# A change to a kernel

A Trainium2 kernel in raw Bass. Each change is traced through the code before it is run; then its result is given, and at the end why.

## The inputs

From the reference program:

~~~python
kernel_name = 'mk_conv_attn_hybrid_d2_conv_nchw512_r4_dbc99f'
~~~

The reference program's inputs, by name, type and shape:

~~~text
x: float32 [16, 128, 28, 28]
L0_conv_dw_w: float32 [128, 1, 3, 3]
L0_conv_dw_b: float32 [128]
L0_conv_bn1_g: float32 [128]
L0_conv_bn1_b: float32 [128]
L0_conv_bn1_m: float32 [128]
L0_conv_bn1_v: float32 [128]
L0_conv_pw_w: float32 [128, 128, 1, 1]
L0_conv_pw_b: float32 [128]
L0_conv_bn2_g: float32 [128]
L0_conv_bn2_b: float32 [128]
L0_conv_bn2_m: float32 [128]
L0_conv_bn2_v: float32 [128]
L1_attn_Wq: float32 [128, 128]
L1_attn_Wk: float32 [128, 128]
L1_attn_Wv: float32 [128, 128]
L1_ffn_Wr: float32 [128, 8]
L1_ffn_W1: float32 [8, 128, 512]
L1_ffn_b1: float32 [8, 512]
L1_ffn_W2: float32 [8, 512, 128]
L1_ffn_b2: float32 [8, 128]
~~~

## The kernel

This version passes the check below. Parts that the changes do not touch are left out, as marked.

~~~python
from contextlib import ExitStack
import concourse.bass as bass
from concourse import mybir
F32 = mybir.dt.float32
F16 = mybir.dt.float16
BF16 = mybir.dt.bfloat16
I32 = mybir.dt.int32
U32 = mybir.dt.uint32
ALU = mybir.AluOpType
ACT = mybir.ActivationFunctionType
AX = mybir.AxisListType
P = 128
IMAGES, SIDE = 16, 28
L = SIDE * SIDE
HALF = L // 2
TOKENS = IMAGES * L
TT, NT = 112, 7
PAD = SIDE + 2
TAPS = 9
PARTS, GROUP_CHANNELS = 4, 32
PLANE = PAD * PAD
EPS = 1e-5
BELOW_QK = 0.25 - 2.0 ** -26
GROUP = 4
DW_THRESH, PW_THRESH = 4.0, 0.001
V_THRESH = 0.3
E, HID = 8, 512
FC = HID // P
WSCALE = 64.0
TILE = 256
REGION = TOKENS + TILE
TILES = (2 * TOKENS + E * (TILE - 1)) // TILE
LEAST_TILES = 2 * TOKENS // TILE
XROWS = E * REGION + (TILES - LEAST_TILES + 1) * TILE
ROW = 2 * P + 6
FULL = L // P
REST = L - FULL * P
REST_AT = {10: (0, 8), 12: (8, 13), 15: (13, 16)}
SKIP = 1.0e6
MAXT = TOKENS // TILE + 1
BANK = 512
DEEP = 4
EARLY_IMAGES = 13
EARLY = -(-(2 * EARLY_IMAGES * L - E * (TILE - 1)) // TILE)
LATE = TILES - EARLY
HELD = IMAGES - 1
assert REST_AT[EARLY_IMAGES - 1][1] == EARLY_IMAGES and FULL == NT - 1
# ... lines 48 to 57 stand in the diff
TAKE = 16
STORE_DEEP = STORE_BATCHES * DEEP
HELD_AT = (0,)
LATE_TABLES_AT = 14
LATE_PARTS = 6
PADS_AT = 30
POOL_CONSTS, FIRST_CONSTS = 30, 5
W_LOADS = 16
GELU_HALF = FC // 2
WEIGHTS_AT = {1: (0, 1, 2, 3), 2: (4, 5), 3: (6, 7)}
FIRST_WEIGHTS = 4
HIGH_AT = {2: (0, 1, 2, 3), 3: (4, 5), 4: (6, 7)}
HIGH_OF = {n: k for k, ns in HIGH_AT.items() for n in ns}
LOADS_AT = {0: (0, 1, 2, 3), 1: (4, 5), 2: (6, 7)}
SPARE_AT = 4
CHANNEL_PARAMETERS = ("dw_b", "pw_b", "bn1_g", "bn1_b", "bn1_m", "bn1_v", "bn2_g", "bn2_b", "bn2_m", "bn2_v")
GN = 2 * NT
LOGITS = NT * P
NORMS = 2 * NT + 1
STEPS = IMAGES + 3
OVER_FIRST = (IMAGES * L - 2 * E * HID) // L
assert max(WEIGHTS_AT) < OVER_FIRST + 3 < 10
LOOP_FROM, LOOP_TO = 10, IMAGES - 2
SUM_PARTS = 7
DVE_STEPS = {"x": 4, "norm": 7, "z": 15}
def build(nc, a, out):
    xs16 = nc.dram_tensor("dispatched_rows", (XROWS, ROW), F16, kind="Internal").ap()
    xs = xs16.bitcast(U32)
    ys = nc.dram_tensor("expert_rows", (2 * TOKENS, P), F32, kind="Internal").ap()
    planes = nc.dram_tensor("conv_planes", (2, 2, P, PLANE), F16, kind="Internal").ap()
    x_img = a["x"].rearrange("b c h w -> b c (h w)")
    out_img = out.rearrange("b c h w -> b c (h w)")
    with ExitStack() as ctx:
# ... lines 91 to 99 left out
        before = sb("before", [P, P], BF16)
        table_warm = sb("table_warm", [P, 1], F32)
        ones = sb("ones", [P, P], BF16)
        causal = sb("causal", [P, TT], BF16)
# ... lines 104 to 119 left out
        xb_x1 = sb("xb_x1", [P, 4 * L], F32)
        xb = xb_x1[:, 0:2 * L].rearrange("p (u l) -> p u l", u=2)
        x1 = xb_x1[:, 2 * L:4 * L].rearrange("p (u l) -> p u l", u=2)
        pad_words = PLANE + PARTS * PLANE
        conv_y = sb("conv_y", [P, pad_words + 3 * L], F32)
# ... lines 125 to 128 left out
        xn64 = conv_y[:, pad_words:pad_words + L]
        h1 = conv_y[:, pad_words + L:pad_words + 2 * L]
        h2 = conv_y[:, pad_words + 2 * L:pad_words + 3 * L]
# ... lines 132 to 147 left out
        xn = part(NT * P)[0:TT, :].rearrange("p (t c) -> p t c", t=NT)
        xt = part(L)
        xf = part(NT * P).rearrange("p (t c) -> p t c", t=NT)
        sq = part(L // 2).bitcast(BF16)
        sk = part(L // 2).bitcast(BF16)
        sv = part(NT * P // 2)[0:TT, :].bitcast(BF16)
        seen_g = sb("seen_g", [P, NT * (L + TT)], BF16)
        seen = seen_g[0:TT, :]
        t2 = part(2 * L).rearrange("p (u l) -> p u l", u=2)
        t2_all = sb("t2_all", [P, IMAGES * L], F32)
        staged = t2_all[:, IMAGES * L - 2 * E * HID:IMAGES * L].rearrange("p (n e h) -> p n e h", n=2, e=E)
# ... lines 159 to 169 left out
        rests = sb("rests", [P, IMAGES * REST], F32)
# ... lines 171 to 175 left out
        over = tbig[:, 1, 0:E * MAXT].rearrange("p (e m) -> p e m", e=E)
        upto = sb("upto", [P, 2 * E, 2 * E], F32)
        region_step = sb("region_step", [P, 2 * E], F32)
        late = sb("late", [P, 5, 2 * E + 1], F32)
        early_base = sb("early_base", [P, E], F32)
        used = sb("used", [P, E + 1], F32)
        tcol = sb("tcol", [P, 4, TILES], F32)
        tile_no = sb("tile_no", [P, TILES], F32)
        tile_row = sb("tile_row", [P, TILES], I32)
        tile_expert = sb("tile_expert", [P, TILES], F32)
        tile_w = sb("tile_w", [P, TILES], I32)
        pad_at = sb("pad_at", [P, E], I32)
        pad_rows = sb("pad_rows", [P, 2, ROW], F16)
        fld = sb("fld", [P, 2, DEEP, 2, 3], F32)
        xrt = sb("xrt", [P, DEEP, 2, TILE], F16)
        ghl = xb_x1[:, 0:2 * FC * TILE].bitcast(F16).rearrange("p (u h k) -> p u h k", u=2, h=2)
        y = conv_y[:, 0:STORE_DEEP * 2 * P].rearrange("p (u s c) -> p u s c", u=STORE_DEEP, s=2)
        mine = sb("mine", [P, 2, DEEP, 2], F32)
        arg = sb("arg", [P, 2, DEEP, 2], F32)
        tanh = sb("tanh", [P, 2, DEEP, 2], F32)
        share = sb("share", [P, 2, DEEP, 2], F32)
        dest = sb("dest", [P, STORE_BATCHES, DEEP, 2], I32)
        w1_place = w1[:, :, :].rearrange("p n c -> p (n c)").bitcast(F32)
        w2_place = w2[:, :, :].rearrange("p n c -> p (n c)").bitcast(F32)
        fetched = p1_area[0:TT, :].rearrange("p (u t k d) -> p u t k d", u=FETCHED, t=NT, k=2)
        behind_y = conv_y[0:TT, STORE_DEEP * 2 * P:STORE_DEEP * 2 * P + 2 * NT * P].rearrange("p (t k d) -> p t k d", t=NT, k=2)
# ... lines 202 to 207 stand in the diff
            "x_loaded_0", "x_loaded_1", "again_0", "again_1", "gstat_ready", "gmean_ready", "gvar_ready", "xn_ready", "xhi_ready", "xlo_ready", "high_out", "plane_out", "stacked_0", "stacked_1", "tile_gate", "plane_gate", "conv_ready",
            "h1_ready", "pwm_ready", "pw_ready", "h2_ready", "x1_ready",
            "stats1_ready", "stats2_ready", "var_ready", "root_ready", "norm_ready",
            "t1_ready", "xn1_ready", "xnt_ready", "xt_ready",
            "q_ready", "k_ready", "v_ready", "sq_ready", "sk_ready", "sv_ready",
            "score_ready", "seen_ready", "tri_ready", "att_ready", "t2_ready", "t2_kept_0", "t2_kept_1",
            "t2t_ready", "logit_read", "xn2_ready", "hi_ready", "lo_ready", "chosen_ready", "rank_ready", "rank_read",
            "rows_ready", "sent_0", "sent_1", "gates", "staged_0", "staged_1", "staged_2", "staged_3", "w_mean", "w_centred", "b1_loaded_2", "b1_loaded_3", "b1_loaded_4", "w_hi_ready", "w_lo_ready",
            "numbers", "tokens_ready", "dve_w", "dve_x", "dve_norm", "dve_z", "dve_tab", "dve_b",
            "dve_early", "early_kept", "tables_early", "tables_late", "pad_ready", "padded",
# ... lines 218 to 224 stand in the diff
            if b < FETCHED:
                return fetched[:, b]
# ... lines 227 to 234 stand in the diff
        PAIRS = IMAGES // 2
        def some(value):
            return not (isinstance(value, int) and value <= 0)
        class Step:
            def __init__(self, k, j, u, held=False):
                self.k, self.j, self.u, self.held = k, j, u, held
            def image(self, d):
                if isinstance(self.k, int) and not 0 <= self.k - d < IMAGES:
                    return None
                if isinstance(self.k, int) and self.held != (d == 4 and self.k - d >= HELD):
                    return None
                return self.k - d, self.j + (self.u - d) // 2, (self.u - d) % 2
            def normed(self):
                return self.image(0) or self.image(2) or self.image(4)
        def held_step(i):
            return Step(i + 4, (i + 4) // 2, i % 2, held=True)
        def steps(eng, body, end=STEPS):
            for k in range(LOOP_FROM):
                body(Step(k, k // 2, k % 2))
            with eng.Fori(LOOP_FROM // 2, LOOP_TO // 2) as j:
                body(Step(2 * j, j, 0))
                body(Step(2 * j + 1, j, 1))
            for k in range(LOOP_TO, end):
                body(Step(k, k // 2, k % 2))
        def chunks(i):
# ... lines 260 to 270 left out
        def table(engine, entries, t, count, most):
            if isinstance(t, int):
                count = min(count, TILES - t)
# ... lines 274 to 278 left out
        def store_uses(b, tiles=TILES):
            return sum(1 for t in range(tiles) if t // DEEP % STORE_BATCHES == b)
# ... lines 281 to 283 left out
        def sum_pair(i):
            return pa if i < COMBINED else psum[(i - COMBINED) % SUM_DEEP]
# ... lines 286 to 290 left out
        def _(sp):
# ... lines 292 to 308 left out
            spare = TILES - LEAST_TILES + 1
# ... lines 310 to 317 left out
            def stack_high(i, j, u):
                if some(64 * j):
                    gate(f"stacked_{u}", 64 * j)
                if some(i - 1):
# ... lines 322 to 336 left out
            def body(step):
# ... lines 338 to 340 left out
                if step.image(3):
# ... lines 342 to 345 left out
                    sp.dma_start(t2_all[:, bass.ds(i * L, L)], t2[:, u, :]).then_inc(S[f"t2_kept_{u}"], 16)
                    sp.dma_start(rests[:, bass.ds(i * REST, REST)], t2[:, u, FULL * P:L]).then_inc(S[f"t2_kept_{u}"], 16)
                    if not isinstance(i, int) or i + 2 < IMAGES:
# ... lines 349 to 352 left out
                if step.image(0) and (not isinstance(step.k, int) or step.k + 2 < IMAGES):
# ... lines 354 to 357 left out
                    sp.wait_ge(S["w_mean"], n + 1)
                    sp.dma_start(staged[P - 1:P, 0, n, :], a["L1_ffn_b1"][n:n + 1]).then_inc(S[f"b1_loaded_{HIGH_OF[n]}"], 16)
                if isinstance(step.k, int):
                    for n in LOADS_AT.get(step.k, ()):
                        stage_weights(n)
                    if step.k == SPARE_AT:
                        pad_spare_tiles()
            steps(sp, body, STEPS - 1)
            sp.wait_ge(S["b2_split"], 2)
            sp.dma_start(b2[0:1, :], b2_tmp[:, 0, :]).then_inc(S["b2_moved"], 16)
            sp.dma_start(b2[1:2, :], b2_tmp[:, 1, :]).then_inc(S["b2_moved"], 16)
            tiles_at = {}
            def take_rows(t):
                count = min(DEEP, TILES - t)
                tiles_at.update(zip(range(t, t + count), table(mybir.EngineType.SP, tile_row, t, count, XROWS - TILE)))
            def load_tile(t):
                q, half = batch_of(t)
                slot = t % DEEP
                if some(2 * (t - DEEP + 1)):
                    sp.wait_ge(S["h_ready"], 2 * (t - DEEP + 1))
                sp.dma_start_transpose(xrt[:, slot, :, :], xs16[bass.ds(tiles_at[t], TILE), 0:2 * P]).then_inc(S[f"xrt_loaded_{slot}"], 16)
                if slot == 0 and some(q - 1):
                    sp.wait_ge(S["dest_ready"], q - 1)
                sp.dma_start(fld[:, half, slot, :, :], xs16[bass.ds(tiles_at[t], TILE), 2 * P:ROW].bitcast(F32).rearrange("(s p) c -> p s c", p=P)).then_inc(S[f"fields_{half}"], 16)
            def place_pad(e):
                if e == 0:
# ... lines 384 to 395 stand in the diff
            take_rows(0)
            for t in range(AHEAD):
                load_tile(t)
            body(Step(STEPS - 1, (STEPS - 1) // 2, (STEPS - 1) % 2))
            for t in range(AHEAD, TILES):
                if PADS_AT <= t < PADS_AT + E:
                    place_pad(t - PADS_AT)
                if t == EARLY:
                    sp.wait_ge(S["sent_0"], sent_before(IMAGES, None))
                    sp.wait_ge(S["sent_1"], sent_before(IMAGES + 1, None))
                    sp.wait_ge(S["padded"], 16 * (E + spare))
# ... lines 407 to 433 stand in the diff
            done = [0]
            def const(ins):
                done[0] += 1
                ins.then_inc(S["pool_const"], 1)
            def settle():
                pool.wait_ge(S["pool_const"], done[0])
            ga = group_avg[:].rearrange("p (g r) -> p g r", r=GROUP)
            const(G.memset(group_avg[:], 1.0 / GROUP))
            const(G.memset(st[:], 0.0))
            const(G.memset(var[:], 1.0))
            settle()
            const(G.affine_select(out=ga, in_=ga, compare_op=ALU.is_ge, fill=0.0, base=0, pattern=[[-GROUP, P // GROUP], [0, GROUP]], channel_multiplier=1))
            settle()
            const(G.affine_select(out=ga, in_=ga, compare_op=ALU.is_ge, fill=0.0, base=GROUP - 1, pattern=[[GROUP, P // GROUP], [0, GROUP]], channel_multiplier=-1))
            assert done[0] == FIRST_CONSTS, done
            const(G.memset(plane[:, :, :], 0.0))
            const(G.memset(ident[:], 0.0))
            const(G.memset(upto[:], 1.0))
            const(G.memset(region_step[:], float(REGION)))
            const(G.memset(ident16[:], 0.0))
            const(G.memset(before[:], 1.0))
            const(G.memset(causal[:], 1.0))
            const(G.memset(ones[:], 1.0))
            const(G.memset(avg_all[:], 1.0 / P))
            const(G.memset(two_rows[:], 1.0))
            const(G.memset(below_qk[:], -BELOW_QK))
# ... lines 460 to 468 left out
            const(G.affine_select(out=causal[:], in_=causal[:], compare_op=ALU.is_ge, fill=0.0, base=0, pattern=[[1, TT]], channel_multiplier=-1))
# ... lines 470 to 473 left out
            const(G.iota(tile_no[:], [[1, TILES]], base=0, channel_multiplier=0, allow_small_or_imprecise_dtypes=True))
# ... lines 475 to 488 left out
            number(G.affine_select(out=token[:, 0:FULL], in_=token[:, 0:FULL], compare_op=ALU.is_ge, fill=0.0, base=TT - 1, pattern=[[-REST, FULL]], channel_multiplier=-1))
            number(G.iota(wrapped[:], [[NT * REST + 1, FULL]], base=1 - L, channel_multiplier=NT, allow_small_or_imprecise_dtypes=True))
            number(G.affine_select(out=wrapped[:], in_=wrapped[:], compare_op=ALU.is_ge, fill=0.0, base=-TT, pattern=[[REST, FULL]], channel_multiplier=1))
            number(G.tensor_tensor(token[:, 0:FULL], token[:, 0:FULL], wrapped[:], ALU.add))
            number(G.iota(token[:, FULL:NT], [[0, 1]], base=NT * (TT - REST) + NT - 1, channel_multiplier=NT, allow_small_or_imprecise_dtypes=True))
            number(G.memset(rest_image[:], 0.0))
            for n in range(1, P // REST):
                number(G.affine_select(out=rest_image[:], in_=rest_image[:], compare_op=ALU.is_ge, fill=float(n * (L - NT * REST)), base=n * REST - 1, pattern=[[0, 1]], channel_multiplier=-1))
# ... lines 497 to 566 left out
            def store_tile(t):
                place, slot = t // DEEP % STORE_BATCHES, t % DEEP
                gate("y_copied", t + 1)
                for s in range(2):
                    if s == 1 and t + 3 < TILES:
                        gate("g_ready", 2 * (t + 3) + 2)
                    pool.indirect_dma_start(
                        ys, bass.IndirectOffsetOnAxis(ap=dest[:, place, slot, s:s + 1].bitcast(U32), axis=0),
                        y[:, t % STORE_DEEP, s, :], None, bounds_check=table_end, oob_is_err=False).then_inc(S[f"stored_{place}"], 16)
            for t in range(TILES):
                for i in range(HELD, IMAGES):
# ... lines 578 to 583 left out
            for i in POOL_SUMS:
                pool.wait_ge(S[f"yl_loaded_{ROW_BUFFER_OF[i]}"], loads_of(i))
                G.tensor_tensor(rows_of(i)[:, :, 0, :], rows_of(i)[:, :, 0, :], rows_of(i)[:, :, 1, :], ALU.add).then_inc(S["ysum_pool"], 1)
        @block.tensor
        def _(pe):
            T = nc.tensor
            pe.wait_ge(S["pool_const"], FIRST_CONSTS)
            def turn_weights():
                pe.wait_ge(S["pool_const"], POOL_CONSTS)
                pe.wait_ge(S["w_loaded"], 16 * W_LOADS)
                for n in range(4):
                    last = T.transpose(pa[:, n * P:(n + 1) * P], w_raw[:, n, :], ident[:])
                last.then_inc(S["w_turned"], 1)
# ... lines 597 to 599 left out
            def group_mean(i):
                if some(i - 2):
# ... lines 602 to 616 left out
            def conv(step, i, j, u, first, end):
# ... lines 618 to 622 left out
                for tap in range(first, end):
                    ky, kx = tap // 3, tap % 3
                    for h in range(2):
                        for g in range(PARTS):
                            last = T.matmul(pa[g * GROUP_CHANNELS:(g + 1) * GROUP_CHANNELS, h * BANK:h * BANK + HALF], tap_w[:, g, tap, :],
                                            stacked_rows[:, u, g, ky + 14 * h:ky + 14 * h + 14, kx:kx + SIDE],
                                            start=(tap == 0), stop=(tap == TAPS - 1), tile_position=(0, g * GROUP_CHANNELS))
                if end == TAPS:
                    last.then_inc(S["conv_ready"], 1)
            def pointwise(step, i):
# ... lines 633 to 638 left out
                for h in range(2):
                    last = T.matmul(pd[:, h * BANK:h * BANK + HALF], pw_masked[:], h1[:, h * HALF:(h + 1) * HALF], start=True, stop=True)
                last.then_inc(S["pw_ready"], 1)
            def turn_x1(step, i, u):
                if isinstance(i, int) and i == 0:
                    pe.wait_ge(S["w_centred"], FIRST_WEIGHTS)
                if some(i):
                    pe.wait_ge(S["sq_ready"], i)
                pe.wait_ge(S["x1_ready"], i + 1)
                for t in range(NT):
                    last = T.transpose(pb[0:TT, t * P:(t + 1) * P], x1[:, u, t * TT:(t + 1) * TT], ident[:])
                last.then_inc(S["t1_ready"], 1)
            def turn_xn(i):
                pe.wait_ge(S["xn1_ready"], i + 1)
                for t in range(NT):
                    last = T.transpose(pb[:, t * P:t * P + TT], xn[:, t, :], ident[0:TT, 0:TT])
                last.then_inc(S["xnt_ready"], 1)
            def project(pair, w, ready):
                for c0, c1 in ((0, BANK), (BANK, L)):
                    last = T.matmul(pair[:, c0:c1], w_t[:, w, :], xt[:, c0:c1], start=True, stop=True)
                last.then_inc(S[ready], 1)
# ... lines 660 to 668 left out
            def values(i):
                if some(i):
                    pe.wait_ge(S["t2_ready"], i)
                pe.wait_ge(S["xt_ready"], i + 1)
                for t in range(NT):
                    last = T.matmul(pc[0:TT, t * P:(t + 1) * P], xt[:, t * TT:(t + 1) * TT], w_t[:, 2, :], start=True, stop=True)
                last.then_inc(S["v_ready"], 1)
            def scores(step, i, ts):
                for t in ts:
                    width = L - t * TT
# ... lines 679 to 689 left out
                    for c0 in range(0, width, BANK):
                        c1 = min(c0 + BANK, width)
                        last = T.matmul(score_pair(t)[0:TT, c0:c1], sk[:, t * TT:(t + 1) * TT], sq[:, t * TT + c0:t * TT + c1], start=True, stop=True)
                    last.then_inc(S["score_ready"], 1)
            def attend(i):
                pe.wait_ge(S["tri_ready"], i + 1)
                pe.wait_ge(S["sv_ready"], i + 1)
                for h in range(2):
                    tiles = [t for t in range(NT) if t * TT < (h + 1) * HALF]
                    for t in tiles:
                        l0 = max(t * TT, h * HALF)
                        last = T.matmul(pc[:, h * BANK + l0 - h * HALF:h * BANK + HALF], sv[:, t * P:(t + 1) * P],
                                        seen[:, t * L + l0:t * L + (h + 1) * HALF], start=(t == 0), stop=(t == tiles[-1]))
                last.then_inc(S["att_ready"], 1)
            def turn_t2(i, u):
                if isinstance(i, int) and i >= IMAGES - 2:
                    pe.wait_ge(S["xn2_ready"], i)
                pe.wait_ge(S["h2_ready"], min(i + 3, IMAGES) if isinstance(i, int) else i + 3)
# ... lines 708 to 716 left out
            def logits(i, u, pair):
                for t in range(FULL):
                    last = T.matmul(pair[:, LOGITS + t * E:LOGITS + (t + 1) * E], t2[:, u, t * P:(t + 1) * P], wr_c[:], start=True, stop=True)
                if chunks(i) > FULL:
                    last = T.matmul(pair[0:height(i, FULL), LOGITS + FULL * E:LOGITS + NT * E], rest_of(i), wr_c[:], start=True, stop=True)
                last.then_inc(S["t2t_ready"], 1)
            def rank(i, pair):
# ... lines 724 to 726 left out
                for t in range(count):
                    last = T.matmul(pair[:, 0:(t + 1) * E].rearrange("p (t e) -> p t e", e=E), ones[:, :],
                                    chosen[:, (t + 1) * E:(t + 2) * E].rearrange("p (k e) -> p k e", k=1).broadcast_to([P, t + 1, E]),
                                    start=False, stop=(t == count - 1))
                last.then_inc(S["rank_ready"], 1)
# ... lines 732 to 777 left out
            def held_t2(i):
                pe.wait_ge(S["h2_ready"], IMAGES)
# ... lines 780 to 791 left out
            def hidden(t):
# ... lines 793 to 795 left out
                for f in range(FC):
                    if f % GELU_HALF == 0 and some(2 * (t - 2) + 1):
                        pe.wait_ge(S["ghl_ready"], 2 * (t - 2) + f // GELU_HALF + 1)
                    for m, (wp, xp) in enumerate(((0, 0), (0, 1), (1, 0))):
                        last = T.matmul(hp[:, f * TILE:(f + 1) * TILE], w1[:, wp, bass.ds(w0 + f * P, P)],
                                        xrt[:, slot, xp, :], start=(m == 0), stop=(m == 2))
                    if f % GELU_HALF == GELU_HALF - 1:
                        last.then_inc(S["h_ready"], 1)
            def output(t):
                w0, c0 = experts[t] * HID, experts[t] * P
                if some(t - 1):
                    pe.wait_ge(S["y_copied"], t - 1)
                pe.wait_ge(S["ghl_ready"], 2 * t + 2)
                for s in range(2):
# ... lines 810 to 812 left out
                    for f in range(FC):
                        for m, (wp, gp) in enumerate(((0, 0), (1, 0), (0, 1))):
                            last = T.matmul(dst, ghl[:, t % 2, gp, f * TILE + s * P:f * TILE + (s + 1) * P],
                                            w2[:, wp, bass.ds(w0 + f * P, P)], start=False, stop=(f == FC - 1 and m == 2))
                last.then_inc(S["y_ready"], 1)
# ... lines 818 to 822 left out
            def turn_sum(i):
                if i <= COMBINED:
                    if some(i):
                        pe.wait_ge(S["o_ready"], i)
                elif i < COMBINED + SUM_DEEP:
                    if i == COMBINED + SUM_DEEP - 1:
                        pe.wait_ge(S["y_copied"], TILES)
                else:
                    pe.wait_ge(S["o_ready"], i + 1 - SUM_DEEP)
                if i in POOL_SUMS:
                    pe.wait_ge(S["ysum_pool"], sums_before(i, POOL_SUMS))
                else:
                    pe.wait_ge(S["ysum_ready"], sums_before(i, VECTOR_SUMS))
                for t in range(NT):
                    last = T.transpose(sum_pair(i)[:, t * P:t * P + TT], rows_of(i)[:, t, 0, :], ident[0:TT, 0:TT])
                last.then_inc(S["yt_ready"], 1)
            take_experts(0, TAKE)
            hidden(0)
            pe.wait_ge(S["t2_ready"], IMAGES)
            hidden(1)
            for t in range(TILES):
                for i in range(HELD, IMAGES):
# ... lines 845 to 849 left out
                if t + 2 < TILES:
                    hidden(t + 2)
                if (t + 3) % TAKE == 0 and t + 3 < TILES:
                    take_experts(t + 3, min(TAKE, TILES - t - 3))
                output(t)
                for i in range(COMBINED):
                    if t == COMBINE_AT + COMBINE_EVERY * i + 2:
                        turn_sum(i)
            for i in range(COMBINED, IMAGES):
                turn_sum(i)
        @block.scalar
        def _(act):
            A = nc.scalar
# ... lines 863 to 872 left out
            def normalise(i, u):
                if some(i):
                    act.wait_ge(S["xlo_ready"], i)
                A.activation(xn64[:, :], xb[:, u, :], ACT.Identity, scale=gs[:, 22:23], bias=shift[:, GN:GN + 1]).then_inc(S["xn_ready"], 1)
            def high_plane(i):
                if some(16 * i):
# ... lines 879 to 884 left out
            def first_relu(i):
                if isinstance(i, int) and i == 0:
                    act.wait_ge(S["consts_ready"], 1)
                if some(i):
# ... lines 889 to 892 left out
            def second_relu(i):
                if some(i):
# ... lines 895 to 898 left out
            def norm_first(ts):
                for t in ts:
                    last = A.activation(xn[:, t, :], pb[0:TT, t * P:(t + 1) * P], ACT.Identity,
                                        scale=rstd[0:TT, t:t + 1], bias=shift[0:TT, t:t + 1])
                last.then_inc(S["xn1_ready"], 1)
            def norm_second(i, pair, ts):
                for t in ts:
                    m = height(i, t)
                    last = A.activation(xf[0:m, t, 0:P - 1], pair[0:m, t * P:t * P + P - 1], ACT.Identity,
                                        scale=rstd[0:m, NT + t:NT + t + 1], bias=shift[0:m, NT + t:NT + t + 1])
                if chunks(i) - 1 in ts:
                    last.then_inc(S["xn2_ready"], 1)
            def copy_xt(i):
                if some(i):
                    act.wait_ge(S["v_ready"], i)
                act.wait_ge(S["xnt_ready"], i + 1)
                A.activation(xt[:, :].rearrange("p (t k) -> p t k", k=TT), pb[:, 0:NT * P].rearrange("p (t k) -> p t k", k=P)[:, :, 0:TT],
                             ACT.Copy).then_inc(S["xt_ready"], 1)
            def see(i, ts):
                for t in ts:
                    if t == 0:
                        if some(i):
                            act.wait_ge(S["att_ready"], i)
                    act.wait_ge(S["score_ready"], i * NT + t + 1)
                    A.activation(seen[:, t * L + t * TT:(t + 1) * L], score_pair(t)[0:TT, 0:L - t * TT], ACT.Sign).then_inc(S["seen_ready"], 1)
            def over_threshold(out_, pair, i, ready, done):
                act.wait_ge(S[ready], i + 1)
                A.activation(out_, pair[:, 0:L], ACT.Relu, bias=below_qk[:, 0:1]).then_inc(S[done], 1)
            def high_rows(i, j, u):
                if some(sent_before(i, j)):
# ... lines 929 to 939 left out
            def body(step):
# ... lines 941 to 949 left out
                if add:
                    if some(add[0]):
# ... lines 952 to 962 left out
                if moe:
                    if some(moe[0]):
# ... lines 965 to 980 left out
            def high_half(t):
                if some(t - 1):
                    act.wait_ge(S["y_ready"], t - 1)
                for h in range(2):
                    act.wait_ge(S["g_ready"], 2 * t + h + 1)
                    A.activation(ghl[:, t % 2, 0, h * 2 * TILE:(h + 1) * 2 * TILE], hidden_half(t, h), ACT.Copy).then_inc(S["g_hi_ready"], 1)
            def gate_tanh(q, half):
                act.wait_ge(S["arg_ready"], q + 1)
                A.activation(tanh[:, half, :, :], arg[:, half, :, :], ACT.Tanh).then_inc(S["tanh_ready"], 1)
            gelu(0)
            high_half(0)
            gate_tanh(0, 0)
            gelu(1)
            high_half(1)
            for t in range(TILES):
                for i in range(HELD, IMAGES):
                    at = HELD_AT[i - HELD]
                    if t == at + 2:
                        deviations(held_step(i))
                    if t == at + 4:
                        act.wait_ge(S["norm_ready"], i + 5)
                        act.wait_ge(S["lo_ready"], i)
                    if at + 4 <= t < at + 8:
                        norm_second(i, pa, range(2 * (t - at - 4), min(2 * (t - at - 3), chunks(i))))
                    if t == at + 8:
                        high_rows(i, i // 2, i % 2)
                if t + 2 < TILES:
                    gelu(t + 2)
                    high_half(t + 2)
# ... lines 1010 to 1020 stand in the diff
            class Chain:
                def __init__(self, name, base):
                    self.name, self.base, self.n = name, base, 0
                def __call__(self, ins, part=None, image=None):
                    ins.then_inc(S[self.name], 1)
                    self.n += 1
                    if part is not None:
                        group_sums(part, image)
                    dve.wait_ge(S[self.name], self.base + self.n)
            def bc_last(ap, n):
                return ap.rearrange("p (t k) -> p t k", k=1).broadcast_to([ap.shape[0], ap.shape[1], n])
            def bc_mid(ap, n):
                return ap.rearrange("p (k e) -> p k e", k=1).broadcast_to([ap.shape[0], n, ap.shape[1]])
            def newton(link, v, r, t0, t1, out_):
                link(V.reciprocal(out_, r))
                link(V.scalar_tensor_tensor(out=t0, in0=out_, scalar=-0.5, in1=out_, op0=ALU.mult, op1=ALU.mult))
                link(V.tensor_tensor(t1, t0, v, ALU.mult))
                link(V.scalar_tensor_tensor(out=out_, in0=t1, scalar=1.5, in1=out_, op0=ALU.add, op1=ALU.mult))
            chan_bn = chan[:, 2:10].rearrange("p (l k) -> p l k", l=2)
            def block_variances():
                dve.wait_ge(S["w_loaded"], 16 * W_LOADS)
                V.tensor_scalar(bn[:, :, 0], chan_bn[:, :, 3], EPS, None, ALU.add).then_inc(S["bn_var"], 1)
            def block_scales():
                link = Chain("dve_set", 0)
                dve.wait_ge(S["bn_root"], 1)
# ... lines 1046 to 1066 left out
            def group_sums(part, image):
# ... lines 1068 to 1074 left out
                elif part == 1:
                    V.bn_stats(gst[:, 6:12], xb[:, u, HALF:L]).then_inc(S["dve_w"], 1)
# ... lines 1077 to 1086 left out
                elif part == 6:
                    dve.wait_ge(S["dve_w"], 3 * i + 3)
                    V.scalar_tensor_tensor(out=gs[:, 9:10], in0=gs[:, 4:5], scalar=float(L // 4), in1=gs[:, 5:6],
                                           op0=ALU.mult, op1=ALU.add).then_inc(S["gstat_ready"], 1)
            def group_variance(i):
                dve.wait_ge(S["gmean_ready"], i + 1)
                V.tensor_scalar(gs[:, 14:15], pc[:, 0:1], 0.25, None, ALU.mult)
                V.tensor_scalar(gs[:, 15:16], pc[:, 1:2], 1.0 / L, EPS, ALU.mult, ALU.add)
# ... lines 1095 to 1097 left out
            def first_stats(pair):
                for t in range(NT):
                    last = V.bn_stats(st[0:TT, 6 * t:6 * t + 6], pair[0:TT, t * P:(t + 1) * P])
                last.then_inc(S["stats1_ready"], 1)
            def second_stats(i, pair):
                for t in range(chunks(i)):
                    m = height(i, t)
                    last = V.bn_stats(st[0:m, 6 * (NT + t):6 * (NT + t) + 6], pair[0:m, t * P:(t + 1) * P])
                last.then_inc(S["stats2_ready"], 1)
# ... lines 1107 to 1118 left out
            def scales(link, step, pair):
# ... lines 1120 to 1135 left out
                V.scalar_tensor_tensor(out=shift[0:TT, 0:NT], in0=ln[0:TT, 0, 0:NT], scalar=-0.5, in1=rstd[0:TT, 0:NT],
                                       op0=ALU.mult, op1=ALU.mult).then_inc(S["norm_ready"], 1)
            def mask_weights(i):
                link = Chain("dve_x", DVE_STEPS["x"] * i)
                dve.wait_ge(S["h1_ready"], i + 1)
                if some(i):
# ... lines 1142 to 1154 left out
            def spikes(out_, in_, i, threshold, ready, done):
                dve.wait_ge(S[ready], i + 1)
                V.tensor_scalar(out_, in_, threshold, None, ALU.is_ge).then_inc(S[done], 1)
            def hide_later(i):
                if some(NT * i + NT):
                    dve.wait_ge(S["seen_ready"], NT * i + NT)
                diag = seen.rearrange("p (t k) -> p t k", k=L + TT)[:, :, 0:TT]
                V.tensor_tensor(diag, diag, bc_mid(causal[0:TT, :], NT), ALU.mult).then_inc(S["tri_ready"], 1)
            def add_attention(i, j, u):
                if some(32 * j):
# ... lines 1165 to 1183 left out
            def route(i, j, u, following, att):
# ... lines 1185 to 1201 left out
                if some(sent_before(i, j)):
# ... lines 1203 to 1207 left out
                link(V.tensor_scalar(token[:, 0:count], token[:, 0:count], float(L), None, ALU.add))
                if count > FULL:
                    V.tensor_scalar(token[:, FULL:NT], token[:, FULL:NT], float(L * (REST_AT[i][1] - REST_AT[i][0] - 1)), None, ALU.add)
# ... lines 1211 to 1234 left out
            def body(step):
                norm, cnv, add, att, moe = (step.image(d) for d in range(5))
                following = step.image(-1) if not isinstance(step.k, int) or step.k + 1 < IMAGES else None
# ... lines 1238 to 1277 left out
                if add:
                    spikes(sv[:, :], pc[0:TT, 0:NT * P], add[0], V_THRESH, "v_ready", "sv_ready")
# ... lines 1280 to 1300 left out
            def tile_experts(link, ends, t0, count, runs):
                ended = tbig[:, 0, 0:count * runs].rearrange("p (t e) -> p t e", e=runs)
                link(V.tensor_tensor(ended, bc_last(tile_no[:, 0:count], runs), bc_mid(ends, count), ALU.is_ge))
                V.tensor_reduce(tile_expert[:, t0:t0 + count], ended, AX.X, ALU.add)
            def tile_rows(link, skips, t0, count, first, runs):
# ... lines 1306 to 1310 left out
                V.tensor_scalar(tile_row[:, t0:t0 + count], tcol[:, 1, 0:count], first, None, ALU.add)
# ... lines 1312 to 1328 left out
            def late_tables(part):
# ... lines 1330 to 1348 left out
                elif part == 5:
                    link(V.tensor_scalar(tcol[:, 2, 0:LATE], tile_expert[:, EARLY:TILES], float(E), -float(E), ALU.is_ge, ALU.mult))
                    link(V.tensor_tensor(tile_expert[:, EARLY:TILES], tile_expert[:, EARLY:TILES], tcol[:, 2, 0:LATE], ALU.add))
                    V.tensor_scalar(tile_w[:, EARLY:TILES], tile_expert[:, EARLY:TILES], float(E - 1), None, ALU.min)
# ... lines 1353 to 1363 left out
            def fields(q, half):
                f = fld[:, half, :, :, :]
                first = q * DEEP
                place, uses = q % STORE_BATCHES, q // STORE_BATCHES
                if some(uses):
                    dve.wait_ge(S[f"stored_{place}"], 32 * DEEP * uses)
                count = min(DEEP, TILES - q * DEEP)
                dve.wait_ge(S[f"fields_{half}"], 8 * DEEP * (q - half) + 16 * count)
                f = f[:, 0:count]
                link = Chain("dve_b", q)
                link(V.tensor_tensor(mine[:, half, 0:count, :], f[:, :, :, 1], bc_last(tile_expert[:, first:first + count], 2), ALU.is_equal))
                V.scalar_tensor_tensor(out=arg[:, half, 0:count, :], in0=mine[:, half, 0:count, :], scalar=0.5, in1=f[:, :, :, 2],
                                       op0=ALU.subtract, op1=ALU.mult).then_inc(S["arg_ready"], 1)
                V.tensor_tensor(dest[:, place, 0:count, :], mine[:, half, 0:count, :], f[:, :, :, 0], ALU.add).then_inc(S["dest_ready"], 1)
            def split(t):
                for h in range(2):
                    dve.wait_ge(S["g_hi_ready"], 2 * t + h + 1)
                    V.tensor_tensor(ghl[:, t % 2, 1, h * 2 * TILE:(h + 1) * 2 * TILE], hidden_half(t, h),
                                    ghl[:, t % 2, 0, h * 2 * TILE:(h + 1) * 2 * TILE], ALU.subtract).then_inc(S["ghl_ready"], 1)
            def gate(q, half):
                dve.wait_ge(S["tanh_ready"], q + 1)
                V.tensor_scalar(share[:, half, :, :], tanh[:, half, :, :], 0.5 / WSCALE, 0.5 / WSCALE, ALU.mult, ALU.add).then_inc(S["gate_ready"], 1)
            def gated(t):
                slot, (q, half) = t % DEEP, batch_of(t)
                dve.wait_ge(S["y_ready"], t + 1)
                if slot == 0:
                    dve.wait_ge(S["gate_ready"], q + 1)
                b0 = (t % 2) * BANK
                V.tensor_tensor(y[:, t % STORE_DEEP, :, :], pd[:, b0:b0 + 2 * P].rearrange("p (s c) -> p s c", s=2),
                                bc_last(share[:, half, slot, :], P), ALU.mult).then_inc(S["y_copied"], 1)
            def sum_rows(i):
                dve.wait_ge(S[f"yl_loaded_{ROW_BUFFER_OF[i]}"], loads_of(i))
                V.tensor_tensor(rows_of(i)[:, :, 0, :], rows_of(i)[:, :, 0, :], rows_of(i)[:, :, 1, :], ALU.add).then_inc(S["ysum_ready"], 1)
# ... lines 1397 to 1405 stand in the diff
            def combine_early(t):
                if t == COMBINE_AT:
                    dve.wait_ge(S["t2_kept_0"], 32 * PAIRS)
                    dve.wait_ge(S["t2_kept_1"], 32 * PAIRS)
                for i in range(COMBINED):
                    at = COMBINE_AT + COMBINE_EVERY * i
                    if t == at:
                        sum_rows(i)
                    if t == at + 2:
                        add_rows(i, 0, SUM_HALF)
                    if t == at + 4:
                        add_rows(i, SUM_HALF, NT)
            fields(0, 0)
            split(0)
            gate(0, 0)
            split(1)
            for t in range(TILES):
                for i in range(HELD, IMAGES):
                    at, step = HELD_AT[i - HELD], held_step(i)
                    norm_link = Chain("dve_norm", DVE_STEPS["norm"] * (i + 4))
                    if t == at + 1:
                        dve.wait_ge(S["t2t_ready"], i + 1)
                        second_stats(i, pa)
                        take_logits(i, pa)
                        variances(norm_link, step)
                    if t == at + 3:
                        norm_link.n = DVE_STEPS["norm"] - 4
                        scales(norm_link, step, pa)
                    if t == at + 4:
                        z_link = route(i, i // 2, i % 2, None, None)
                    if t == at + 9:
                        place(z_link, i, i % 2, pa)
                        low_rows(i, i % 2)
                if LATE_TABLES_AT <= t < LATE_TABLES_AT + LATE_PARTS:
                    late_tables(t - LATE_TABLES_AT)
                gated(t)
                if t % DEEP == 2 and t + 2 < TILES:
                    q, half = batch_of(t + 2)
                    fields(q, half)
                if t + 2 < TILES:
                    split(t + 2)
                if t % DEEP == DEEP - 1 and t + 1 < TILES:
# ... lines 1448 to 1454 stand in the diff
                if i + SUM_AHEAD in VECTOR_SUMS:
                    sum_rows(i + SUM_AHEAD)
                add_rows(i, 0, NT)
_INS = ["x"] + ["L0_conv_" + n for n in ("dw_w", "dw_b", "bn1_g", "bn1_b", "bn1_m", "bn1_v", "pw_w", "pw_b", "bn2_g", "bn2_b", "bn2_m", "bn2_v")] \
    + ["L1_attn_" + n for n in ("Wq", "Wk", "Wv")] + ["L1_ffn_" + n for n in ("Wr", "W1", "b1", "W2", "b2")]
def kernel(**inputs):
    import numpy as _np
    import concourse.bacc as _bacc
    from concourse import mybir as _mybir
    from concourse.bass_utils import run_bass_kernel_spmd as _run
    nc = _bacc.Bacc("TRN2", target_bir_lowering=False, num_devices=1)
    arrays, args = {}, {}
    for name in _INS:
        v = _np.ascontiguousarray(inputs[name])
        arrays[f"in_{name}"] = v
        args[name] = nc.dram_tensor(f"in_{name}", v.shape, _mybir.dt.from_np(v.dtype), kind="ExternalInput").ap()
    shape = tuple(inputs["x"].shape)
    out = nc.dram_tensor("out_0", shape, _mybir.dt.float32, kind="ExternalOutput").ap()
    build(nc, args, out)
    r = _run(nc, [arrays], core_ids=[0])
    return r.results[0]["out_0"]
~~~

## The check

Each version is built for the chip and then run in the instruction-level simulator with its race detector on. The run must end, and the outputs must be finite and agree with the reference within bounds. A version can fail by a data race, a semaphore race, a deadlock, NaN or inf, wrong values, a read of memory that it has not written, or a refusal by the build. The simulator fills memory that was never written with NaN and refuses most reads of bytes that still belong to an earlier tile.

## Change 1, to the kernel above

~~~diff
--- before.py
+++ after.py
@@ -48,10 +48,11 @@
 AHEAD = 4
 KNOWN = -(-((2 * EARLY_IMAGES * L + E * (TILE - 1)) // TILE + 1) // DEEP) * DEEP
 FETCHED = 6
-ROW_BUFFER_OF = (0, 1, 2, 3, 4, 5, 6, 0, 1, 2, 3, 7, 8, 9, 10, 4)
+ROW_BUFFER_OF = (0, 1, 2, 3, 4, 5, 6, 0, 1, 2, 7, 8, 3, 9, 10, 4)
 SUM_DEEP, SUM_AHEAD, SUM_HALF = 4, 2, 4
-COMBINED, COMBINE_AT, COMBINE_EVERY = 4, 92, 3
-FETCH_AT, FETCHED_AMONG = 96, 7
+OUT_BUFFER_OF = (0, 1, 2, 3, 4, 5, 6, 7, 0, 1, 2, 3, 4, 5, 6, 7)
+COMBINED, COMBINE_AT, COMBINE_EVERY = 4, 93, 3
+FETCH_AT, FETCHED_AMONG = 91, 7
 POOL_SUMS = (7, 8, 9, 11, 12, 13)
 VECTOR_SUMS = tuple(i for i in range(IMAGES) if i not in POOL_SUMS)
 STORE_BATCHES = 4
@@ -202,6 +203,7 @@
         over_w1 = w1_place[0:TT, 0:4 * NT * P].rearrange("p (u t k d) -> p u t k d", u=2, t=NT, k=2)
         over_w2 = w2_place[0:TT, 0:4 * NT * P].rearrange("p (u t k d) -> p u t k d", u=2, t=NT, k=2)
         o = seen_g[:, 0:2 * SUM_DEEP * L].bitcast(F32).rearrange("p (u l) -> p u l", u=SUM_DEEP)
+        o_late = xb_x1[:, 0:SUM_DEEP * L].rearrange("p (u l) -> p u l", u=SUM_DEEP)
         S = {n: sem(n) for n in (
             "w_loaded", "dw_loaded", "pool_const", "w_turned", "w_copied", "consts_ready", "bn_var", "bn_root",
             "dve_taps", "taps_ready", "dve_set", "b2_split", "b2_moved",
@@ -218,7 +220,7 @@
             "xrt_loaded_0", "xrt_loaded_1", "xrt_loaded_2", "xrt_loaded_3", "fields_0", "fields_1",
             "h_ready", "g_ready", "g_hi_ready", "ghl_ready", "arg_ready", "tanh_ready", "gate_ready",
             "dest_ready", "y_ready", "y_copied", "stored_0", "stored_1", "stored_2", "stored_3",
-            "yl_loaded_0", "yl_loaded_1", "yl_loaded_2", "yl_loaded_3", "yl_loaded_4", "yl_loaded_5", "yl_loaded_6", "yl_loaded_7", "yl_loaded_8", "yl_loaded_9", "yl_loaded_10", "ysum_ready", "ysum_pool", "yt_ready", "o_ready", "out_0", "out_1", "out_2", "out_3",
+            "yl_loaded_0", "yl_loaded_1", "yl_loaded_2", "yl_loaded_3", "yl_loaded_4", "yl_loaded_5", "yl_loaded_6", "yl_loaded_7", "yl_loaded_8", "yl_loaded_9", "yl_loaded_10", "ysum_ready", "ysum_pool", "yt_ready", "o_ready", "out_0", "out_1", "out_2", "out_3", "out_4", "out_5", "out_6", "out_7",
         )}
         def rows_of(i):
             b = ROW_BUFFER_OF[i]
@@ -227,8 +229,16 @@
             if b == FETCHED:
                 return behind_y
             return over_w1[:, b - 7] if b < 9 else over_w2[:, b - 9]
+        y_img = ys.rearrange("(b p r) d -> b p (r d)", b=IMAGES, p=TT)
+        def load_y(eng, i):
+            eng.dma_start(rows_of(i).rearrange("p t k d -> p (t k d)"), y_img[i]).then_inc(S[f"yl_loaded_{ROW_BUFFER_OF[i]}"], 16)
         def loads_of(i):
             return 16 * ROW_BUFFER_OF[:i + 1].count(ROW_BUFFER_OF[i])
+        def out_of(i):
+            b = OUT_BUFFER_OF[i]
+            return o[:, b, :] if b < SUM_DEEP else o_late[:, b - SUM_DEEP, :]
+        def outs_before(i):
+            return 16 * OUT_BUFFER_OF[:i].count(OUT_BUFFER_OF[i])
         def sums_before(i, owned):
             return sum(1 for n in owned if n <= i)
         block = ctx.enter_context(nc.Block())
@@ -384,12 +394,9 @@
                     sp.wait_ge(S["tables_late"], 1)
                 place = table(mybir.EngineType.SP, pad_at, e, 1, XROWS - TILE)[0]
                 sp.dma_start(xs[bass.ds(place, TILE), :].rearrange("(s p) c -> p s c", p=P), pad_rows[:, :, :].bitcast(U32)).then_inc(S["padded"], 16)
-            y_img = ys.rearrange("(b p r) d -> b p (r d)", b=IMAGES, p=TT)
-            def load_y(i):
-                sp.dma_start(rows_of(i).rearrange("p t k d -> p (t k d)"), y_img[i]).then_inc(S[f"yl_loaded_{ROW_BUFFER_OF[i]}"], 16)
             def store_out(i):
                 sp.wait_ge(S["o_ready"], i + 1)
-                sp.dma_start(out_img[i], o[:, i % SUM_DEEP, :]).then_inc(S[f"out_{i % SUM_DEEP}"], 16)
+                sp.dma_start(out_img[i], out_of(i)).then_inc(S[f"out_{OUT_BUFFER_OF[i]}"], 16)
             sp.wait_ge(S["tables_early"], 1)
             for u in range(2):
                 sp.wait_ge(S[f"sent_{u}"], sent_before(EARLY_IMAGES + (EARLY_IMAGES - u) % 2, None))
@@ -407,27 +414,28 @@
                 if t % DEEP == 0:
                     take_rows(t)
                 load_tile(t)
-                if t == FETCH_AT:
-                    for b in range(STORE_BATCHES):
-                        sp.wait_ge(S[f"stored_{b}"], 32 * store_uses(b, KNOWN))
-                if FETCH_AT <= t < FETCH_AT + FETCHED_AMONG:
-                    load_y(t - FETCH_AT)
-            for i in range(COMBINED):
+            for b in range(STORE_BATCHES):
+                sp.wait_ge(S[f"stored_{b}"], 32 * store_uses(b, KNOWN))
+            for i in range(2):
                 sp.wait_ge(S["yt_ready"], i + 1)
-                load_y(FETCHED_AMONG + i)
-                if i < COMBINED - 1:
-                    store_out(i)
+                load_y(sp, 7 + i)
+                store_out(i)
+            sp.wait_ge(S["yt_ready"], 3)
+            load_y(sp, 9)
             sp.wait_ge(S["h_ready"], 2 * TILES)
-            for i in (11, 12):
-                load_y(i)
-            store_out(COMBINED - 1)
+            load_y(sp, 10)
+            load_y(sp, 11)
+            store_out(2)
+            sp.wait_ge(S["yt_ready"], 4)
+            load_y(sp, 12)
+            store_out(3)
             for b in range(STORE_BATCHES):
                 sp.wait_ge(S[f"stored_{b}"], 32 * store_uses(b))
             sp.wait_ge(S["y_ready"], TILES)
             for i in (13, 14):
-                load_y(i)
+                load_y(sp, i)
             sp.wait_ge(S["yt_ready"], 5)
-            load_y(15)
+            load_y(sp, 15)
         @block.gpsimd
         def _(pool):
             G = nc.gpsimd
@@ -1010,11 +1018,16 @@
                 if t % DEEP == 2 and t + 2 < TILES:
                     q, half = batch_of(t + 2)
                     gate_tanh(q, half)
+                if t == FETCH_AT:
+                    for b in range(STORE_BATCHES):
+                        act.wait_ge(S[f"stored_{b}"], 32 * store_uses(b, KNOWN))
+                if FETCH_AT <= t < FETCH_AT + FETCHED_AMONG:
+                    load_y(act, t - FETCH_AT)
             for i in range(COMBINED, IMAGES):
                 act.wait_ge(S["o_ready"], i + 1)
-                act.dma_start(out_img[i], o[:, i % SUM_DEEP, :]).then_inc(S[f"out_{i % SUM_DEEP}"], 16)
-            for u in range(SUM_DEEP):
-                act.wait_ge(S[f"out_{u}"], 16 * IMAGES // SUM_DEEP)
+                act.dma_start(out_img[i], out_of(i)).then_inc(S[f"out_{OUT_BUFFER_OF[i]}"], 16)
+            for u in range(2 * SUM_DEEP):
+                act.wait_ge(S[f"out_{u}"], 16 * OUT_BUFFER_OF.count(u))
         @block.vector
         def _(dve):
             V = nc.vector
@@ -1397,9 +1410,9 @@
             def add_rows(i, t0, t1):
                 if t0 == 0:
                     dve.wait_ge(S["yt_ready"], i + 1)
-                    if some(16 * (i // SUM_DEEP)):
-                        dve.wait_ge(S[f"out_{i % SUM_DEEP}"], 16 * (i // SUM_DEEP))
-                last = V.tensor_tensor(o[:, i % SUM_DEEP, :].rearrange("p (q t) -> p t q", t=NT)[:, t0:t1], sum_pair(i)[:, 0:NT * P].rearrange("p (t k) -> p t k", k=P)[:, t0:t1, 0:TT],
+                    if some(outs_before(i)):
+                        dve.wait_ge(S[f"out_{OUT_BUFFER_OF[i]}"], outs_before(i))
+                last = V.tensor_tensor(out_of(i).rearrange("p (q t) -> p t q", t=NT)[:, t0:t1], sum_pair(i)[:, 0:NT * P].rearrange("p (t k) -> p t k", k=P)[:, t0:t1, 0:TT],
                                        t2_all[:, i * L:(i + 1) * L].rearrange("p (t k) -> p t k", k=TT)[:, t0:t1], ALU.add)
                 if t1 == NT:
                     last.then_inc(S["o_ready"], 1)
@@ -1448,7 +1461,8 @@
                     q, half = batch_of(t + 1)
                     gate(q, half)
                 combine_early(t)
-            combine_early(TILES)
+            for t in range(TILES, COMBINE_AT + COMBINE_EVERY * (COMBINED - 1) + 5):
+                combine_early(t)
             for i in range(COMBINED, COMBINED + SUM_AHEAD):
                 sum_rows(i)
             for i in range(COMBINED, IMAGES):
~~~

### Trace

1. Hunks in order.
- Constants: `ROW_BUFFER_OF` gives image 10 buffer 7, image 11 buffer 8 and image 12 buffer 3. `OUT_BUFFER_OF` is new. `COMBINE_AT` goes 92 to 93 and `FETCH_AT` 96 to 91.
- `o_late` is a view of `xb_x1[:, 0:4*L]`.
- Four semaphores `out_4` to `out_7` are added.
- `y_img` and `load_y(eng, i)` are hoisted; `out_of` and `outs_before` are new.
- SP: `store_out` uses `out_of`. The seven fetches leave the tile loop, and the tail is reordered.
- ACT: the `stored_*` waits and `load_y(act, 0..6)` join its tile loop. Output stores and final waits cover eight buffers.
- DVE: `add_rows` uses the new buffers, and the `combine_early` tail runs over a range.

2. Constants. TOKENS = 12544. TILES = 27128 // 256 = 105. EARLY = ceil(18344 / 256) = 72. KNOWN = 22424 // 256 + 1 = 88, already a multiple of 4. In `store_uses(b, 88)` there are 22 batches, so places 0 and 1 have 24 tiles (768) and places 2 and 3 have 20 (640).

3. Does every combine event happen? `at` = 93, 96, 99, 102. `sum_rows` falls at those tiles, the first add at 95, 98, 101, 104, and the second add at 97, 100, 103, 106. The loop covers t = 0..104. The new tail is `range(105, 93 + 9 + 5)` = 105, 106, so image 3's second half runs at 106 and raises `o_ready` to 4. On PE `turn_sum` falls at t = 95, 98, 101, 104, all below 105. No event is lost.

4. Can ACT's new wait at t = 91 close a cycle? By then ACT has issued `gelu(93)` and `high_half(93)`. Storing tile 87 needs `y_copied` 88 and `g_ready` 2*90+2 = 182, and ACT has already produced up to 188. `gated(87)` needs `y_ready` 88 and a `gate_ready` whose tanh ACT issued long before. Nothing needed lies behind the wait in ACT's queue. DVE then waits at t = 93 for `yl_loaded_0` = 16, issued by ACT at 91. Before that DVE's `split(95)` needs ACT's t = 93 work, which needs PE and no DVE combine. `sum_rows(1)` at 96 needs the ACT load at 92, and `sum_rows(3)` at 102 needs the one at 94. No cycle.

5. Could `stored_2 >= 640` be met by tile 88, which is batch 22 and also place 2? `fields(22)` waits `stored_2 >= 32 * DEEP * 5` = 640 before writing the `dest` that tile 88 uses, and `store_tile(88)` follows through `y_copied`. Place 0's batch 24 is likewise held for 768, and the others follow the same rule. Each count is exact, so the case that the Trainium skill's DMA page warns of, a later transfer filling the count of an earlier one on the same semaphore, does not arise.

6. Do loads 0..6 overwrite live bytes, now that they come from another queue? Buffers 0..5 lie in `p1_area` and 6 in `conv_y` words 4096 to 5887 of 6852. The `stored_*` waits imply DVE, PE and Pool progress to tile 87, past the held image's last work at t = 15. DMAs from these areas are the harder part: SP copied `t2` with `t2_kept_*`, and the old fetch was on SP too. The DMA page says that sharing a queue does not order completions, so SP program order was never a guarantee. The printed DVE wait for `t2_kept_*` = 32*8 comes at t = 93, after ACT's load at 91. Who waits earlier? Image 15's logits read `rest_of(i)`, which `REST_AT[15] = (13, 16)` fills from images 13 to 15 by a DMA on the same `t2_kept_u`. Reading them correctly needs the full counts before tile 1. That wait would stand in `held_t2`, whose lines are left out. Row sends are settled at `t == EARLY` (72) by `sent_0` and `sent_1` before the tile is loaded, which precedes tile 87's store. The printed lines show no hole, though the `t2_kept` link is not printed.

7. Is `ys` ready for images 0..6? The KNOWN wait is the same one that guarded them before, with KNOWN unchanged and above the early images' last possible tile. The SP tail repeats it before images 7 to 12, all below EARLY_IMAGES = 13. Images 13..15 follow the full `store_uses(b)` waits.

8. Row buffers in SP's tail:
- 7, 8, 9 to buffers 0, 1, 2 after `yt_ready` 1, 2, 3. Each transpose is the last reader of that buffer.
- 10, 11 to buffers 7, 8 (`w1`) after `h_ready` = 210, the last reader of w1.
- 12 to buffer 3 after `yt_ready` 4.
- 13, 14 to buffers 9, 10 (`w2`) after `y_ready` 105.
- 15 to buffer 4 after `yt_ready` 5.

`loads_of(12)` = 32, `loads_of(10)` = 16 and `loads_of(7)` = 32. Image 7's increments come only after DVE's wait for 16, by way of `ysum_ready` and `yt_ready`. Buffers 1 to 4 behave the same way.

9. Does SP's tail block itself? `load_tile(104)` needs `h_ready` 202. `store_out(0)` needs `o_ready` 1 (DVE t = 97), and `store_out(1)` needs 2 (t = 100). `yt_ready` 3 comes at PE t = 101, `h_ready` 210 at t = 102, `o_ready` 3 at DVE t = 103, `yt_ready` 4 at PE t = 104 and `o_ready` 4 at DVE 106. None of these engines needs loads 7 or later before then. `yt_ready` 5 needs `o_ready` 4 and `sum_rows(4)`, whose rows came from ACT. `sum_rows(10)` runs on DVE before `add_rows(8)`, and load 10 is already behind no later output. Free of cycles.

10. Is `o_late` safe? It covers words 0..3135 of `xb_x1`, exactly its size. `ghl` covers words 0..2047. `add_rows(4)` is the first writer, after `yt_ready` 5, which PE raises after `output(104)`, the last `ghl` reader; the TensorE page says that matmuls complete in program order. ACT's `ghl` writes were waited through `g_hi_ready` in `split`. Images 5..7 follow. `x1` and `xb` are phase-one data, finished long before.

11. Output reuse. Image 8 takes buffer 0: `outs_before(8)` = 16 on `out_0`, from SP's store of image 0. Images 12..15 wait 16 on `out_4..7`, from ACT's stores of 4..7, each issued after `o_ready` i+1. The second increment on each semaphore follows the first's wait. The final waits are 32 on eight semaphores, matching two stores each. The early half-adds wait once, at t0 == 0, which covers the second half.

12. PSUM: images 0..3 use `pa` with `o_ready >= i`. Image 4 takes `psum[0]` after `o_ready` 4, and image 7 waits `y_copied` 105. Later ones wait `o_ready` i-3, the previous user of the same pair. The new output depth does not alter this.

13. Legality: the loads and stores are plain same-dtype DMAs from ACT, an HWDGE issuer. SP's transposes may run beside ordinary DMAs. `o_late` is a view and uses no space; four more semaphores are a small growth.

14. The riskiest new access is ACT's fetch into `p1_area` at t = 91. It is closed by `act.wait_ge(S[f"stored_{b}"], ...)`, with the `t2_kept` link resting on left-out lines. No fault is found; the forecast is a pass.

Verdict before the run: it passes the check (chance of passing: 86 in 100).

### Result

The version passed the check. It also gave the right result on a Trainium2 chip.

## Why change 1 passed

A near version deadlocked:

~~~text
DeadlockException: Deadlock detected!
simulate(): machine quiescent with 11 timeline(s) still parked — deadlock:
  Core 0: DVE waits for PE, PE waits for DVE.
  The program has branches, so an instruction said to be still to come may never run.
  Core 0: DVE is stuck at I-23251 (TensorTensor, kernel.py:1415): yt_ready (Sem227) is 4 and must be >= 5. PE I-18156 (Matmult, kernel.py:845) would add 1, but comes 7 instructions after I-18149, where PE is stuck; 11 more instructions would add to it.
[cut]
~~~

From that version to this one:

~~~diff
--- before.py
+++ after.py
@@ -1462,5 +1462,6 @@
                     gate(q, half)
                 combine_early(t)
-            combine_early(TILES)
+            for t in range(TILES, COMBINE_AT + COMBINE_EVERY * (COMBINED - 1) + 5):
+                combine_early(t)
             for i in range(COMBINED, COMBINED + SUM_AHEAD):
                 sum_rows(i)
~~~

The change moves `COMBINE_AT` from 92 to 93. Image 3 then has `at` = 93 + 3*3 = 102, and its second half-add, the one with `t1 == NT` that increments `o_ready`, falls at t = 106. `TILES` is 105, so the main loop ends at t = 104. The new tail `for t in range(TILES, COMBINE_AT + COMBINE_EVERY * (COMBINED - 1) + 5)` runs 105 and 106 and reaches it. In the kernel before the change that event fell at 101 + 4 = 105, exactly what the single `combine_early(TILES)` covered.

The near version keeps that single call with 93, so the add at 106 is never issued and `o_ready` stops at 3. On PE, `turn_sum(4)` takes the branch `i <= COMBINED` and waits for `o_ready` 4. DVE moves on to `add_rows(4, 0, NT)` and waits for `yt_ready` 5. The message shows DVE with `yt_ready` at 4, needing 5, and 11 later increments, which are images 5 to 15. PE's own wait is cut from the message; `o_ready` >= 4 is the likely one. The rule comes from the code: an increment scheduled at a fixed t needs a loop that reaches that t.

The trace in hindsight. The forecast was right. Step 3 decided it: it listed the second half-adds at 97, 100, 103 and 106, and showed that the new tail covers 105 and 106. The last step named ACT's fetch at t = 91 as the riskiest access, while the near run exercises the tail of step 3. Step 6 rested on left-out lines for the `t2_kept` link. Steps 4 and 12 relied on `gelu` and the `psum` list, whose bodies are left out. The pass on simulator and chip shows no fault from step 6's doubt there, but does not print the wait that closes it.

To carry over. When a start constant of work staged inside a tile loop moves later, recompute the last staged event, here 93 + 3*3 + 4 = 106, and check that the loop and its tail reach it, above all where that event carries a semaphore increment.
